# Prologue of the fused attention and MoE kernel: first activation load split in two, first q/k group pipelined by halves with ScalarE copies and DMAs

A Trainium2 kernel in raw Bass, reviewed for correctness before it was run.

## The reference

~~~python
import numpy as np
import jax
import jax.numpy as jnp
def _softmax(x, axis=-1):
    return jax.nn.softmax(x, axis=axis)
def _gelu(x):
    return jax.nn.gelu(x, approximate=True)
def _silu(x):
    return jax.nn.silu(x)
def _sigmoid(x):
    return jax.nn.sigmoid(x)
def _layernorm(x, axis=-1, eps=1e-05):
    m = jnp.mean(x, axis=axis, keepdims=True)
    v = jnp.var(x, axis=axis, keepdims=True)
    return (x - m) / jnp.sqrt(v + eps)
def _scatter_add(tgt, idx, src, axis=0):
    return tgt.at[idx].add(src)
def _segment_sum(src, seg, n):
    return jax.ops.segment_sum(src, seg, n)
kernel_name = 'mk_seq_preln_d1_jaxref_r4_d279df'
def setup_inputs(seed: int=0):
    np.random.seed(seed)
    _w = jnp.asarray
    def _L0_attn_setup():
        import jax, jax.numpy as jnp
        import numpy as np
        N_HEADS = 16
        def _rope_tables(C, d_head):
            i = jnp.arange(d_head // 2, dtype=jnp.float32)
            theta = jnp.power(10000.0, -2.0 * (i - 1.0) / d_head)
            ang = jnp.arange(C, dtype=jnp.float32)[:, None] * theta[None, :]
            return (jnp.cos(ang), jnp.sin(ang))
        def _rotate(t, cos, sin):
            te, to = (t[..., 0::2], t[..., 1::2])
            re = te * cos - to * sin
            ro = te * sin + to * cos
            return jnp.stack([re, ro], axis=-1).reshape(t.shape)
        key = jax.random.key(seed)
        k1, k2, k3 = jax.random.split(key, 3)
        B, C, D = (2, 512, 256)
        x = jax.random.normal(k1, (B, C, D), dtype=jnp.float32)
        Wqkv = jax.random.normal(k2, (D, 3 * D), dtype=jnp.float32) * 0.02
        Wout = jax.random.normal(k3, (D, D), dtype=jnp.float32) * 0.02
        bout = jnp.zeros((D,), dtype=jnp.float32)
        return {'x': x, 'Wqkv': Wqkv, 'Wout': Wout, 'bout': bout}
    _L0_attn_in = _L0_attn_setup()
    def _L0_ffn_setup():
        import jax, jax.numpy as jnp
        import numpy as np
        D_MODEL = 256
        EXPERT_DIM = 128
        N_EXPERTS = 8
        TOP_K = 2
        def _sq_relu(h):
            return jnp.square(jax.nn.relu(h))
        key = jax.random.key(seed)
        ks = jax.random.split(key, 6)
        s = 0.02
        x = jax.random.normal(ks[0], (2, 512, D_MODEL), dtype=jnp.float32)
        Ws1 = jax.random.normal(ks[1], (D_MODEL, EXPERT_DIM), dtype=jnp.float32) * s
        Ws2 = jax.random.normal(ks[2], (EXPERT_DIM, D_MODEL), dtype=jnp.float32) * s
        W1 = jax.random.normal(ks[3], (N_EXPERTS, D_MODEL, EXPERT_DIM), dtype=jnp.float32) * s
        W2 = jax.random.normal(ks[4], (N_EXPERTS, EXPERT_DIM, D_MODEL), dtype=jnp.float32) * s
        Wr = jax.random.normal(ks[5], (D_MODEL, N_EXPERTS), dtype=jnp.float32) * s
        return {'x': x, 'Ws1': Ws1, 'Ws2': Ws2, 'W1': W1, 'W2': W2, 'Wr': Wr}
    _L0_ffn_in = _L0_ffn_setup()
    _d = {'L0_attn_x': _L0_attn_in['x'], 'L0_attn_Wqkv': _L0_attn_in['Wqkv'], 'L0_attn_Wout': _L0_attn_in['Wout'], 'L0_attn_bout': _L0_attn_in['bout'], 'L0_ffn_Ws1': _L0_ffn_in['Ws1'], 'L0_ffn_Ws2': _L0_ffn_in['Ws2'], 'L0_ffn_W1': _L0_ffn_in['W1'], 'L0_ffn_W2': _L0_ffn_in['W2'], 'L0_ffn_Wr': _L0_ffn_in['Wr']}
    _x0 = _d['L0_attn_x']
    _d['L0_attn_x'] = jax.random.normal(jax.random.fold_in(jax.random.key(seed), 1), (8, 1024, 256), dtype=_x0.dtype)
    del _x0
    return _d
def reference(L0_attn_x, L0_attn_Wqkv, L0_attn_Wout, L0_attn_bout, L0_ffn_Ws1, L0_ffn_Ws2, L0_ffn_W1, L0_ffn_W2, L0_ffn_Wr):
    def _L0_attn_ref(x, Wqkv, Wout, bout):
        import jax, jax.numpy as jnp
        import numpy as np
        N_HEADS = 16
        def _rope_tables(C, d_head):
            i = jnp.arange(d_head // 2, dtype=jnp.float32)
            theta = jnp.power(10000.0, -2.0 * (i - 1.0) / d_head)
            ang = jnp.arange(C, dtype=jnp.float32)[:, None] * theta[None, :]
            return (jnp.cos(ang), jnp.sin(ang))
        def _rotate(t, cos, sin):
            te, to = (t[..., 0::2], t[..., 1::2])
            re = te * cos - to * sin
            ro = te * sin + to * cos
            return jnp.stack([re, ro], axis=-1).reshape(t.shape)
        B, C, D = x.shape
        H = N_HEADS
        dh = D // H
        qkv = x @ Wqkv
        q, k, v = jnp.split(qkv, 3, axis=-1)
        q = q.reshape(B, C, H, dh).transpose(0, 2, 1, 3)
        k = k.reshape(B, C, H, dh).transpose(0, 2, 1, 3)
        v = v.reshape(B, C, H, dh).transpose(0, 2, 1, 3)
        cos, sin = _rope_tables(C, dh)
        q_rot = _rotate(q, cos, sin)
        k_rot = _rotate(k, cos, sin)
        scale = 1.0 / jnp.sqrt(jnp.asarray(dh, dtype=x.dtype))
        num = jnp.exp(jnp.einsum('bhqd,bhkd->bhqk', q_rot, k_rot) * scale)
        den = jnp.sum(jnp.exp(jnp.einsum('bhqd,bhkd->bhqk', q, k) * scale), axis=-1, keepdims=True)
        attn = num / den
        causal = jnp.tril(jnp.ones((C, C), dtype=bool))
        attn = jnp.where(causal[None, None], attn, 0.0)
        y = jnp.einsum('bhqk,bhkd->bhqd', attn, v)
        y = y.transpose(0, 2, 1, 3).reshape(B, C, D)
        return y @ Wout + bout
    def _L0_ffn_ref(x, Ws1, Ws2, W1, W2, Wr):
        import jax, jax.numpy as jnp
        import numpy as np
        D_MODEL = 256
        EXPERT_DIM = 128
        N_EXPERTS = 8
        TOP_K = 2
        def _sq_relu(h):
            return jnp.square(jax.nn.relu(h))
        shape = x.shape
        xf = x.reshape(-1, D_MODEL)
        out_shared = _sq_relu(xf @ Ws1) @ Ws2
        logits = xf @ Wr
        top_vals, top_idx = jax.lax.top_k(logits, TOP_K)
        rw = jax.nn.softmax(top_vals.astype(jnp.float32), axis=-1).astype(x.dtype)
        onehot = jax.nn.one_hot(top_idx, N_EXPERTS, dtype=x.dtype)
        prob = jnp.einsum('tk,tke->te', rw, onehot)
        prob = jnp.trunc(prob)
        h = _sq_relu(jnp.einsum('td,edf->tef', xf, W1))
        y = jnp.einsum('tef,efd->ted', h, W2)
        out_routed = jnp.einsum('ted,te->td', y, prob)
        return (out_shared + out_routed).reshape(shape)
    x = L0_attn_x
    x = x + _L0_attn_ref(_layernorm(x, axis=-1), L0_attn_Wqkv, L0_attn_Wout, L0_attn_bout)
    x = x + _L0_ffn_ref(_layernorm(x, axis=-1), L0_ffn_Ws1, L0_ffn_Ws2, L0_ffn_W1, L0_ffn_W2, L0_ffn_Wr)
    return x
_drawn_inputs = setup_inputs
def setup_inputs(seed=0):
    import zlib
    import numpy as np
    out = dict(_drawn_inputs(seed))
    spreads = {'L0_attn_bout': (0.0, 0.1)}
    factors = {}
    for name, (base, spread) in spreads.items():
        noise = np.random.default_rng([zlib.crc32(name.encode()), seed]).standard_normal(out[name].shape)
        drawn = base * np.exp(spread * noise) if base else spread * noise
        out[name] = jnp.asarray(drawn.astype(out[name].dtype))
    for name, factor in factors.items():
        out[name] = (out[name] * factor).astype(out[name].dtype)
    return out
~~~

## The kernel before

This version passed the check below.

Parts that the change does not touch are left out, as marked.

~~~python
import concourse.bass as bass
from concourse import mybir
from contextlib import ExitStack
import numpy as np
F32 = mybir.dt.float32
BF16 = mybir.dt.bfloat16
I32 = mybir.dt.int32
ALU = mybir.AluOpType
ACT = mybir.ActivationFunctionType
AXIS_X = mybir.AxisListType.X
B, C, D = 8, 1024, 256
H, DH = 16, 16
HG = 4
G = H // HG
P = 128
NB = C // P
KC = D // P
E, F = 8, 128
HALF = C // 2
PARTS, TERMS = 3, 6
ROWS = TERMS * DH
EPS = 1e-5
SCALE = 1.0 / DH ** 0.5
RING = 3
Q_TERMS = (0, 0, 0, 1, 1, 2)
K_TERMS = (0, 1, 2, 0, 1, 0)
FILLS = 2 * TERMS
CHUNKS = [
# ... lines 29 to 34 left out
DIAGONALS = {2: [(0, 2, 512), (640, 1, 0)], 3: [(0, 2, 512), (768, 1, 0)], 4: [(0, 2, 384)]}
MASKS = {c: len(d) * HG for c, d in DIAGONALS.items()}
MASKS_UNIT = sum(MASKS.values())
ORDER = [5, (0,), 1, (1,), 8, (2,), 7, (3,), 4, (4,), 7]
# ... lines 39 to 46 left out
STEPS = unit_steps()
NSTEP = len(STEPS)
LAST_STEP = {c: max(s for s, x in enumerate(STEPS) if x[:2] == ("num", c)) for c in range(5)}
FIRST_DEN = next(s for s, x in enumerate(STEPS) if x[0] == "den")
FIRST_NUM = next(s for s, x in enumerate(STEPS) if x[0] == "num")
PIECES = [(0, 0), (0, 1), (1, 0), (1, 1), (2, 0), (2, 1), (2, 2), (3, 1), (3, 0), (3, 2), (4, 0), (4, 1)]
PV_STEPS = [
# ... lines 54 to 58 left out
PV_AT = [dict(zip(steps, PIECES)) for steps in PV_STEPS]
CHUNK_END = [(0, 1), (1, 1), (2, 2), (3, 2), (4, 1)]
Y_FIRST, Y_LAST = [(0, 0), (3, 0)], [(3, 1), (4, 1)]
TAKE_Y = [47, 42, 40, 39]
LOW_LAG = 3
RECIPROCALS = (27, 27, 20, 27)
SIDE = [
# ... lines 66 to 76 left out
IN_TWO = {("v", 0), ("v", 1), ("v", 2), ("v", 3), ("qk", 0), ("qk", 2)}
FFN = [("up", 0), ("up", 1), ("down", 0), ("up", 2), ("down", 1), ("up", 3), ("down", 2), ("down", 3)]
PAIR_OF = (1, 1, 0, 0)
LAST_TILES = [("route", 0), ("ffn", 0), ("ffn", 1), ("route", 1), ("ffn", 2), ("ffn", 3), ("route", 2),
              ("ffn", 4), ("ffn", 5), ("ffn", 6), ("ffn", 7)]
TILES = {"v": 4, "xt": 4, "qk": 4 * G, "norm": 4, "acc": 8, "t2": 4, "route": 3, "ffn": 8, "gen": 12 * E}
STATS2 = (1, 20)
STATS1 = {(1, 47): 0, (2, 7): 1, (2, 11): 2, (2, 14): 3, (2, 48): 4}
COPY = (1, 22)
GAP = (2, 2)
BRANCH = (3, 34)
# ... lines 88 to 91 left out
def block(nc, x, w_qkv, w_out, b_out, ws1, ws2, w1, w2, wr, cos_in, sin_in, out):
    x_v = x.rearrange("b (n p) d -> b p n d", p=P)
    out_v = out.rearrange("b (n p) d -> b p n d", p=P)
    scratch = nc.dram_tensor("qk_parts", (2, PARTS, 2, DH * HG, C), BF16, kind="Internal").ap()
    with ExitStack() as ctx:
        def sb(name, shape, dt=F32):
            return ctx.enter_context(nc.sbuf_tensor(name, shape, dt))
        def ps(name, shape):
            return ctx.enter_context(nc.psum_tensor(name, shape, F32))
        def sem(name):
            return ctx.enter_context(nc.semaphore(name))
# ... lines 103 to 145 left out
        routed_i = sb("routed_i", [1, 1], I32)
        gate = sb("gate", [P, 2 * P])
        w1_now = sb("w1_now", [P, KC, F])
        w2_now = sb("w2_now", [P, D])
        scores = ps("scores", [P, RING, 2 * HALF])
        y_ps = ps("y_ps", [P, HALF])
        side = ps("side", [P, HALF])[:, :]
        loaded = sem("loaded")
        tables_loaded = sem("tables_loaded")
        more_loaded = sem("more_loaded")
        consts = sem("consts")
        weights_ready = sem("weights_ready")
        x_loaded = sem("x_loaded")
        plain_sent = sem("plain_sent")
        rot_sent = sem("rot_sent")
        plain_stacked = [sem("plain_stacked0"), sem("plain_stacked1")]
        rot_stacked = [sem("rot_stacked0"), sem("rot_stacked1")]
        out_sent = sem("out_sent")
        scores_ready = sem("scores_ready")
        exp_done = sem("exp_done")
        masked = sem("masked")
        chunk_used = sem("chunk_used")
        y_ready = sem("y_ready")
        y_taken = sem("y_taken")
        spread_ready = sem("spread_ready")
# ... lines 171 to 176 left out
        middle_ready = sem("middle_ready")
        low_ready = sem("low_ready")
        x_acc_used = sem("x_acc_used")
        x_copied = sem("x_copied")
        gap_ready = sem("gap_ready")
        gap_exped = sem("gap_exped")
        weight_ready = sem("weight_ready")
        hidden_ready = sem("hidden_ready")
        routed_ready = sem("routed_ready")
        expert_loaded = sem("expert_loaded")
        gate_ready = sem("gate_ready")
        out_ready = sem("out_ready")
        program = ctx.enter_context(nc.Block())
        MORE_LOADS = 13
        held = {e: sem(f"held_{e}") for e in ("sp", "pool", "pe", "dve")}
        def at1(b, per, k):
            return b * per + k + 1
        def score_tile(n):
            return scores[:, n % RING, :]
        def bank(n):
            n %= 2 * RING
            return scores[:, n // 2, n % 2 * HALF:(n % 2 + 1) * HALF]
        def at(b, per, k):
            return b * per + k
        stage = probs[:, 0, 0, 0:KC * 2 * D].rearrange("p (k n) -> p k n", k=KC)
        @program.sync
        def _(sp):
            w_qkv_v = w_qkv.rearrange("(k p) n -> p k n", p=P)
            sp.dma_start(x_in[:, :, :], x_v[0]).then_inc(x_loaded, 16)
            sp.dma_start(stage, w_qkv_v[:, :, 0:2 * D]).then_inc(loaded, 16)
            sp.dma_start(cos_sb[:, :], cos_in).then_inc(tables_loaded, 16)
            sp.dma_start(sin_sb[:, :], sin_in).then_inc(tables_loaded, 16)
            sp.dma_start(w_v[:, :, :], w_qkv_v[:, :, 2 * D:3 * D]).then_inc(more_loaded, 16)
            wo_v = w_out.rearrange("(p a j d) n -> a j d p n", p=2, a=2, j=HG)
            for a in range(2):
                for j in range(HG):
                    sp.dma_start(w_o[32 * j + DH * a:32 * j + DH * (a + 1), :, :], wo_v[a, j]).then_inc(more_loaded, 16)
            sp.dma_start(bias[:, :], b_out.rearrange("(a n) -> a n", a=1).to_broadcast([P, D])).then_inc(more_loaded, 16)
            sp.dma_start(ws1_sb[:, :, :], ws1.rearrange("(k p) f -> p k f", p=P)).then_inc(more_loaded, 16)
            sp.dma_start(ws2_sb[:, :], ws2).then_inc(more_loaded, 16)
            sp.dma_start(wr_sb[:, :, 0:E], wr.rearrange("(k p) e -> p k e", p=P)).then_inc(more_loaded, 16)
            def send_parts(b, g):
                parity = g % 2
                for half in range(2):
                    for kind, sent, stacked in ((0, plain_sent, plain_stacked), (1, rot_sent, rot_stacked)):
                        if half == 0 and not (isinstance(b, int) and b == 0 and g == 0):
                            sp.wait_ge(stacked[1 - parity], at(b, 2 * FILLS * 16, (g + parity) // 2 * FILLS * 16))
                            sp.sem_inc(held["sp"], 1)
                        sp.wait_ge(low_ready, at(b, 16, 4 * g + 2 * half + kind + 1))
                        sp.sem_inc(held["sp"], 1)
                        sp.dma_start(scratch[kind, :, :, :, half * HALF:(half + 1) * HALF].rearrange("c s r t -> (s r) c t"),
                                     parts[:, kind, :, :]).then_inc(sent, 16)
                        if half == 1:
                            if kind == 0 and not (isinstance(b, int) and b == 0 and g < 2):
                                sp.wait_ge(scores_ready, at(b, G * NSTEP, (g - 1) * NSTEP))
                                sp.sem_inc(held["sp"], 1)
                            fill_stacks(b, g, kind, sent, stacked)
            def fill_stacks(b, g, kind, sent, stacked):
                parity = g % 2
                sp.wait_ge(sent, at(b, 8 * 16, 2 * 16 * (g + 1)))
                sp.sem_inc(held["sp"], 1)
                src = scratch[kind].rearrange("c s (d h) t -> c s d (h t)", h=HG)
                for a, terms in enumerate((Q_TERMS, K_TERMS)):
                    for term, part in enumerate(terms):
                        sp.dma_start(stack[term:ROWS:TERMS, parity, kind, a, :], src[part, a]).then_inc(stacked[parity], 16)
            def batch(b, first, last):
                for g in range(G):
# ... lines 244 to 247 left out
                    if g == 1 and not last:
                        sp.wait_ge(x_copied, at(b, 1, 1))
                        sp.sem_inc(held["sp"], 1)
                        sp.dma_start(x_in[:, :, :], x_v[b + 1]).then_inc(x_loaded, 16)
                if not first:
                    for pair in range(G):
                        send_out(b - 1, pair)
            def send_out(b, g):
                sp.wait_ge(out_ready, at(b, G, g + 1))
                sp.sem_inc(held["sp"], 1)
                sp.wait_ge(taken["gen"], at1(b, TILES["gen"], TILES["gen"]))
                sp.sem_inc(held["sp"], 1)
                sp.dma_start(out_v[b][:, 2 * g:2 * g + 2, :], x_mid[:, 2 * g:2 * g + 2, :]).then_inc(out_sent, 16)
            sp.sem_inc(out_sent, 1)
            send_parts(0, 0)
            batch(0, True, False)
            with sp.Fori(1, B - 1) as b:
                batch(b, False, False)
            batch(B - 1, False, True)
            for g in range(G):
                send_out(B - 1, g)
            sp.wait_ge(out_sent, at1(B, 16 * G, 0))
        @program.gpsimd
        def _(pool):
            nc.gpsimd.memset(ones[:, :], 1.0).then_inc(consts, 1)
            nc.gpsimd.memset(wr_sb[:, :, E:32], 0.0).then_inc(consts, 1)
            nc.gpsimd.memset(ident[:, :], 0.0).then_inc(consts, 1)
            nc.gpsimd.memset(swap[:, :], 0.0).then_inc(consts, 1)
            nc.gpsimd.memset(v_sb[:, :, :, :, :], 0.0).then_inc(consts, 1)
            pool.wait_ge(consts, 5)
            swap_v = swap[:, :].rearrange("p (u w v) -> p w u v", w=2, v=HG)
            for w in range(2):
# ... lines 280 to 284 left out
            def mask(b, g, c):
                for j in range(HG):
                    step = LAST_STEP[c] - (HG - 1 - j if c < 4 else 1 - j // 2)
                    pool.wait_ge(exp_done, at(b, G * NSTEP, g * NSTEP + step + 1))
                    pool.sem_inc(held["pool"], 1)
                    for col, n, stride in DIAGONALS[c]:
# ... lines 291 to 296 left out
                        nc.gpsimd.affine_select(out=v, in_=v, compare_op=ALU.is_ge, fill=0.0, base=0,
                                                pattern=pattern, channel_multiplier=-1).then_inc(masked, 1)
            def low_part(b, g, t):
                if t % 2 == 0:
                    pool.wait_ge(raw_ready, at(b, 8, 2 * g + t // 2 + 1))
                    nc.gpsimd.tensor_tensor(rot[:, :], raw[:, :], cos_sb[:, t // 2 * HALF:(t // 2 + 1) * HALF], ALU.mult)
                pool.wait_ge(middle_ready, at(b, 16, 4 * g + t + 1))
                nc.gpsimd.tensor_tensor(parts[:, t % 2, 2, :], rest[:, :], parts[:, t % 2, 1, :], ALU.subtract
                                        ).then_inc(low_ready, 1)
            def load_experts(b):
                pool.wait_ge(routed_ready, at(b, 1, 1))
                pool.sem_inc(held["pool"], 1)
                count = pool.value_load(routed_i[0:1, 0:1], min_val=0, max_val=C)
                with pool.If(count > 0):
                    with pool.Fori(0, E) as e:
                        pool.wait_ge(taken["gen"], at1(b, TILES["gen"], 0) + e * 12)
                        pool.sem_inc(held["pool"], 1)
                        pool.dma_start(w1_now[:, :, :], w1[bass.ds(e, 1)].rearrange("e (k p) f -> p (e k) f", p=P)
                                       ).then_inc(expert_loaded, 16)
                        pool.dma_start(w2_now[:, :], w2[bass.ds(e, 1)].rearrange("e f d -> f (e d)")
                                       ).then_inc(expert_loaded, 16)
                with pool.Else():
                    pool.sem_inc(expert_loaded, 32 * E)
            def batch(b, first, last):
                for g in range(G):
                    for s in range(NSTEP):
                        if (g, s) == COPY:
                            if not first:
                                pool.wait_ge(x_acc_used, at(b, 1, 0))
                            else:
                                pool.wait_ge(x_loaded, 16)
                            nc.gpsimd.tensor_tensor(x_acc[:, :, :], x_in[:, :, :],
                                                    bias[:, :].unsqueeze(1).to_broadcast([P, NB, D]), ALU.add
                                                    ).then_inc(x_copied, 1)
                        for c in DIAGONALS:
                            if s == LAST_STEP[c] + 1:
                                mask(b, g, c)
                        kind, t = SIDE[g].get(s - LOW_LAG, ("none", 0))
                        if kind == "qk" and runs("qk", g, first, last):
                            b1, g1 = (b, g + 1) if g < G - 1 else (b + 1, 0)
                            low_part(b1, g1, t)
                        if (g, s) == BRANCH and not first:
                            load_experts(b - 1)
            pool.wait_ge(loaded, 16)
            for k in range(KC):
                for g in range(G):
                    for a in range(2):
                        src = stage[:, k, a * D + g * HG * DH:a * D + (g + 1) * HG * DH].rearrange("p (h d) -> p d h", d=DH)
                        dst = w_qk[:, k, g, a * HG * DH:(a + 1) * HG * DH].rearrange("p (d h) -> p d h", h=HG)
                        last = nc.gpsimd.tensor_copy(dst, src)
            last.then_inc(weights_ready, 1)
            pool.wait_ge(tables_loaded, 32)
            for t in range(4):
                low_part(0, 0, t)
            pool.wait_ge(more_loaded, 16 * MORE_LOADS)
            batch(0, True, False)
            with pool.Fori(1, B - 1) as b:
                batch(b, False, False)
            batch(B - 1, False, True)
            load_experts(B - 1)
        @program.scalar
        def _(act):
            def batch(b, first):
                for g in range(G):
                    for s, step in enumerate(STEPS):
                        act_step(b, first, g, s, step)
                        if (g, s) == GAP and not first:
                            exp_gap(b - 1)
            def act_step(b, first, g, s, step):
                n = g * NSTEP + s
                act.wait_ge(scores_ready, at(b, G * NSTEP, n + 1))
                src = score_tile(n)
                if step[0] == "den":
                    _, j, i = step
                    if s == FIRST_DEN and not (first and g < 2):
                        act.wait_ge(den_used, at(b, G, g - 1))
                    nc.scalar.activation(src, src, ACT.Exp, scale=SCALE,
                                         accum_out=den[:, g % 2, i, j:j + 1]).then_inc(exp_done, 1)
# ... lines 375 to 377 left out
                if j == 0 and not (first and chunk < 2):
                    act.wait_ge(chunk_used, at(b, 5 * G, chunk - 1))
                if j == 0 and first and chunk < 2:
                    act.wait_ge(weights_ready, 1)
                if c < 4:
                    nc.scalar.activation(probs[:, chunk % 2, j, :], src, ACT.Exp, scale=SCALE).then_inc(exp_done, 1)
                else:
                    nc.scalar.activation(probs[:, chunk % 2, j:j + 2, 0:HALF], src.rearrange("p (a n) -> p a n", a=2),
                                         ACT.Exp, scale=SCALE).then_inc(exp_done, 1)
            def exp_gap(b):
                act.wait_ge(gap_ready, at(b, 1, 1))
                nc.scalar.activation(gap_exp[:, :], gap[:, :], ACT.Exp).then_inc(gap_exped, 1)
            batch(0, True)
            with act.Fori(1, B) as b:
                batch(b, False)
            exp_gap(B - 1)
        @program.tensor
        def _(pe):
            pe.wait_ge(consts, 8)
            def scores_step(b, first, g, s, step):
                n = g * NSTEP + s
                if n >= RING:
                    pe.wait_ge(exp_done, at(b, G * NSTEP, n - RING + 1))
                elif not first:
                    user = max(m for m in range(G * NSTEP) if m % RING == n)
# ... lines 403 to 443 left out
            def v_tile(b, t, i):
# ... lines 445 to 447 left out
                if i == 1:
                    mm.then_inc(full["v"], 1)
            def xt_tile(b, t, side=side):
                pe.wait_ge(xn_ready, at(b, 4, t + 1))
                for k in range(KC):
                    for i in range(2):
                        mm = nc.tensor.transpose(side[:, (2 * k + i) * P:(2 * k + i + 1) * P], xn[:, t % 2, i, k * P:(k + 1) * P],
                                                 ident[:, :])
                mm.then_inc(full["xt"], 1)
            def qk_tile(b, g, t, k, side=side):
                half = t // 2
                if t % 2 == 0:
                    if t == 0 and k == 0 and g == 0:
                        pe.wait_ge(taken["xt"], at(b, 4, 4))
                    mm = nc.tensor.matmul(side, w_qk[:, k, g, :], xnt[:, k, half * HALF:(half + 1) * HALF],
                                          start=k == 0, stop=k == KC - 1)
                    if k == 0:
                        return
                else:
                    pe.wait_ge(low_ready, at(b, 16, 4 * g + t))
                    for i in range(PARTS):
                        mm = nc.tensor.matmul(side, swap[:, :], parts[:, 0, i, :], start=i == 0, stop=i == PARTS - 1)
                mm.then_inc(full["qk"], 1)
            def norm_tile(b, pair, t, side=side):
                pe.wait_ge(spread_ready, at(b, 4, 2 * pair + t + 1))
                for i in range(NB // 2):
                    mm = nc.tensor.transpose(side[:, i * P:(i + 1) * P], spread[t][:, i * P:(i + 1) * P], ident[:, :])
                mm.then_inc(full["norm"], 1)
            def acc_tile(b, pair, t, side=side):
                if t == 0:
# ... lines 478 to 505 left out
            def ffn_tile(b, t, side=side):
# ... lines 507 to 511 left out
                else:
                    pe.wait_ge(hidden_ready, at(b, 4, pair + 1))
                    for i in range(2):
                        mm = nc.tensor.matmul(side[:, i * D:(i + 1) * D], hidden2[:, pair % 2, i * P:(i + 1) * P], ws2_sb[:, :],
                                              start=True, stop=True)
                mm.then_inc(full["ffn"], 1)
            def experts(b, before=()):
                pe.wait_ge(routed_ready, at(b, 1, 1))
                pe.sem_inc(held["pe"], 1)
                count = pe.value_load(routed_i[0:1, 0:1], min_val=0, max_val=C)
                with pe.If(count > 0):
# ... lines 523 to 525 left out
                    with pe.Fori(0, E) as e:
# ... lines 527 to 529 left out
                        for pair in range(4):
                            pe.wait_ge(gate_ready, at(b, 4 * E, pair + 1) + e * 4)
                            pe.wait_ge(taken["gen"], base + 3 * pair)
                            for i in range(2):
                                mm = nc.tensor.transpose(side[:, i * P:(i + 1) * P], gate[:, i * P:(i + 1) * P], ident[:, :])
                            mm.then_inc(full["gen"], 1)
                            pe.wait_ge(taken["gen"], base + (3 * pair + 1))
                            for k in range(KC):
                                mm = nc.tensor.matmul(side[:, 0:2 * P], w1_now[:, k, :], xn2t[:, k, 2 * pair * P:2 * (pair + 1) * P],
                                                      start=k == 0, stop=k == KC - 1)
                            mm.then_inc(full["gen"], 1)
                            pe.wait_ge(taken["gen"], base + (3 * pair + 2))
                            for i in range(2):
                                mm = nc.tensor.matmul(side[:, i * D:(i + 1) * D], hidden[:, i * P:(i + 1) * P], w2_now[:, :],
                                                      start=True, stop=True)
                            mm.then_inc(full["gen"], 1)
                with pe.Else():
                    pe.sem_inc(full["gen"], TILES["gen"])
# ... lines 548 to 582 left out
            def batch(b, first, last):
                before = [("qk", b, 3)] + ([] if first else [("ffn", b - 2, TILES["ffn"] - 1), ("gen", b - 2, TILES["gen"] - 1)])
                for g in range(G):
                    parity = g % 2
                    for s, step in enumerate(STEPS):
                        if s == FIRST_DEN:
                            pe.wait_ge(plain_stacked[parity], at(b, 2 * FILLS * 16, (g // 2 + 1) * FILLS * 16))
                        if s == FIRST_NUM:
                            pe.wait_ge(rot_stacked[parity], at(b, 2 * FILLS * 16, (g // 2 + 1) * FILLS * 16))
                        scores_step(b, first, g, s, step)
                        if s in PV_AT[g]:
                            heads_step(b, first, g, s)
                        before = side_step(b, first, last, g, s, before)
                        if (g, s) == BRANCH and not first:
                            experts(b - 1, before)
                            before = before + [("gen", b - 1, TILES["gen"] - 1)]
            for t in range(4):
                xt_tile(0, t, bank(t))
            pe.wait_ge(weights_ready, 1)
            for t in range(4):
                for k in range(KC if t % 2 == 0 else 1):
                    qk_tile(0, 0, t, k, bank(4 + t))
            pe.wait_ge(more_loaded, 16 * MORE_LOADS)
            pe.wait_ge(taken["qk"], 4)
            batch(0, True, False)
            with pe.Fori(1, B - 1) as b:
                batch(b, False, False)
            batch(B - 1, False, True)
            last = B - 1
            for t in range(2):
                norm_tile(last, 1, t, bank(t))
            for t in range(4):
                acc_tile(last, 1, t, bank(2 + t))
            for t in range(4):
                t2_tile(last, t, bank(t))
            pe.wait_ge(taken["t2"], at(last, 4, 4))
# ... lines 619 to 626 left out
        def _(dve):
            def settle():
                dve.drain()
            def inverse_root(n, var, result):
# ... lines 631 to 637 left out
                for i in range(3):
# ... lines 639 to 643 left out
                    settle()
            def block_stats(src, t):
                for i in (2 * t, 2 * t + 1):
                    nc.vector.bn_stats(stats[:, i, :], src[:, i, :])
            def layernorm_stats(which):
# ... lines 649 to 652 left out
                inverse_root(NB, mean_var[:, which, :, 1], rstd[:, which, :])
            def layernorm(src, which, t, ready):
                for i in range(2):
                    blk = 2 * t + i
# ... lines 657 to 659 left out
            def v_tile(b, first, t):
                if t == 0 and not first:
                    dve.wait_ge(chunk_used, at(b, 5 * G, 0))
                dve.wait_ge(full["v"], at(b, 4, t + 1))
                for a in range(2):
                    src = side.rearrange("p (i q a c) -> p i q a c", i=2, a=2, c=HG * DH)[:, :, :, a, :]
# ... lines 666 to 669 left out
                last.then_inc(taken["v"], 1)
            def xt_tile(b, t, side=side):
                dve.wait_ge(full["xt"], at(b, 4, t + 1))
                nc.vector.tensor_copy(xnt[:, :, 2 * t * P:(2 * t + 2) * P], side.rearrange("p (k n) -> p k n", k=KC)
                                      ).then_inc(taken["xt"], 1)
                if t < 2:
                    layernorm(x_in, 0, t + 2, xn_ready)
            def split(kind, src):
                nc.vector.tensor_copy(parts[:, kind, 0, :], src)
                settle()
                nc.vector.tensor_tensor(rest[:, :], src, parts[:, kind, 0, :], ALU.subtract)
            def middle(kind):
                settle()
                nc.vector.tensor_copy(parts[:, kind, 1, :], rest[:, :]).then_inc(middle_ready, 1)
            def qk_tile(b, g, t, very_first, side=side):
                half = t // 2
                cols = slice(half * HALF, (half + 1) * HALF)
                dve.wait_ge(full["qk"], at(b, 16, 4 * g + t + 1))
                if not (very_first and half == 0):
                    dve.wait_ge((plain_sent, rot_sent)[t % 2], at(b, 8 * 16, 16 * (2 * g + half)))
                if t % 2 == 0:
                    if not (very_first and t == 0):
                        dve.wait_ge(low_ready, at(b, 16, 4 * g + t))
                    nc.vector.tensor_copy(raw[:, :], side).then_inc(taken["qk"], 1)
                    dve.drain().then_inc(raw_ready, 1)
                    split(0, raw[:, :])
                    middle(0)
                else:
                    dve.wait_ge(low_ready, at(b, 16, 4 * g + t))
                    nc.vector.tensor_tensor(rest[:, :], side, sin_sb[:, cols], ALU.mult).then_inc(taken["qk"], 1)
                    settle()
                    nc.vector.tensor_tensor(rot[:, :], rot[:, :], rest[:, :], ALU.add)
                    settle()
                    split(1, rot[:, :])
                    middle(1)
# ... lines 705 to 716 left out
            def take_y(b, g, t):
# ... lines 718 to 724 left out
                else:
                    nc.vector.tensor_tensor(y, y_ps[:, :], y, ALU.add).then_inc(y_taken, 1)
                settle()
            def norm_tile(b, pair, t, side=side):
                dve.wait_ge(full["norm"], at(b, 4, 2 * pair + t + 1))
                y = y_sb[:, pair, (1 - t) * HALF:(2 - t) * HALF]
                nc.vector.tensor_tensor(y, side, y, ALU.mult).then_inc(taken["norm"], 1)
            def acc_tile(b, pair, t, side=side):
                if pair == 0 and t == 0:
# ... lines 734 to 736 left out
                blocks = slice(2 * t, 2 * t + 2)
                dve.wait_ge(full["acc"], at(b, 8, 4 * pair + t + 1))
                src = side.rearrange("p (i d) -> p i d", i=2)
                into = x_mid if pair else x_acc
                nc.vector.tensor_tensor(into[:, blocks, :], src, x_acc[:, blocks, :], ALU.add).then_inc(taken["acc"], 1)
                if pair:
                    if t == 3:
# ... lines 744 to 747 left out
            def t2_tile(b, t, side=side):
                dve.wait_ge(full["t2"], at(b, 4, t + 1))
                nc.vector.tensor_copy(xn2t[:, :, 2 * t * P:(2 * t + 2) * P], side.rearrange("p (k n) -> p k n", k=KC)
                                      ).then_inc(taken["t2"], 1)
                if t < 2:
                    layernorm(x_mid, 1, t + 2, xn2_ready)
            def route_tile(b, t, side=side):
                dve.wait_ge(full["route"], at(b, TILES["route"], t + 1))
                if t == 0:
                    nc.vector.tensor_copy(logits_t[:, :], side[:, 0:2 * P]).then_inc(taken["route"], 1)
# ... lines 758 to 761 left out
                else:
                    nc.vector.tensor_reduce(routed[:, :], side[0:1, 0:NB], AXIS_X, ALU.add).then_inc(taken["route"], 1)
                    settle()
                    nc.vector.tensor_copy(routed_i[:, :], routed[:, :]).then_inc(routed_ready, 1)
                if t == 1:
# ... lines 767 to 769 left out
                    settle()
                    nc.vector.tensor_tensor(gap[:, :], top[:, :, 1], top[:, :, 0], ALU.subtract).then_inc(gap_ready, 1)
            def route(b):
                dve.wait_ge(gap_exped, at(b, 1, 1))
# ... lines 774 to 778 left out
            def ffn_tile(b, t, side=side):
                what, pair = FFN[t]
                dve.wait_ge(full["ffn"], at(b, TILES["ffn"], t + 1))
                if what == "up":
                    h = hidden2[:, pair % 2, :]
                    nc.vector.tensor_scalar(h, side[:, 0:2 * P], 0.0, None, ALU.max).then_inc(taken["ffn"], 1)
                    settle()
                    nc.vector.tensor_tensor(h, h, h, ALU.mult).then_inc(hidden_ready, 1)
                else:
                    y = x_mid[:, 2 * pair:2 * pair + 2, :]
# ... lines 789 to 791 left out
            def experts(b):
# ... lines 793 to 795 left out
                with dve.If(count > 0):
# ... lines 797 to 800 left out
                    with dve.Fori(0, E) as e:
                        base = at(b, TILES["gen"], 0) + e * 12
                        for pair in range(4):
# ... lines 804 to 807 left out
                            settle()
                            dve.wait_ge(full["gen"], base + (3 * pair + 1))
                            nc.vector.tensor_copy(gate[:, :], side[:, 0:2 * P]).then_inc(taken["gen"], 1)
                            settle()
                            dve.wait_ge(full["gen"], base + (3 * pair + 2))
                            nc.vector.scalar_tensor_tensor(hidden2[:, 0, :], side[:, 0:2 * P], 0.0, gate[:, :], ALU.max, ALU.mult)
                            settle()
                            nc.vector.tensor_tensor(hidden[:, :], hidden2[:, 0, :], hidden2[:, 0, :], ALU.mult
                                                    ).then_inc(taken["gen"], 1)
                            dve.wait_ge(full["gen"], base + (3 * pair + 3))
                            x = x_mid[:, 2 * pair:2 * pair + 2, :]
                            nc.vector.tensor_tensor(x, side.rearrange("p (i d) -> p i d", i=2), x, ALU.add
# ... lines 820 to 825 left out
            def batch(b, first, last):
                for g in range(G):
                    b0, g0 = (b, g - 1) if g else (b - 1, G - 1)
                    for s in range(NSTEP):
# ... lines 830 to 840 left out
                        if (g, s) in STATS1 and not last:
                            t0 = STATS1[g, s]
                            if t0 == 0:
                                dve.wait_ge(x_loaded, at(b, 16, 32))
                            if t0 < 4:
                                block_stats(x_in, t0)
                            else:
                                layernorm_stats(0)
                                for t0 in range(2):
                                    layernorm(x_in, 0, t0, xn_ready)
                        if s == TAKE_Y[g]:
                            take_y(b, g, 0)
                        if kind == "v":
                            v_tile(b, first, t)
                        elif kind == "xt":
                            xt_tile(b + 1, t)
                        elif kind == "qk":
                            b1, g1 = (b, g + 1) if g < G - 1 else (b + 1, 0)
                            qk_tile(b1, g1, t, False)
                        elif kind == "norm":
                            norm_tile(b - PAIR_OF[g], PAIR_OF[g], t)
                        elif kind == "acc":
                            acc_tile(b - PAIR_OF[g], PAIR_OF[g], t)
                        elif kind == "t2":
                            t2_tile(b - 1, t)
                        elif kind == "route":
                            if t == 2:
                                route(b - 1)
                            route_tile(b - 1, t)
                        elif kind == "ffn":
                            ffn_tile(b - 1, t)
                        if (g, s) == BRANCH and not first:
                            experts(b - 1)
                    take_y(b, g, 1)
            dve.sem_inc(taken["ffn"], 1)
            dve.sem_inc(taken["gen"], 1)
            dve.wait_ge(x_loaded, 16)
            for t in range(4):
                block_stats(x_in, t)
            layernorm_stats(0)
            for t in range(2):
                layernorm(x_in, 0, t, xn_ready)
            for t in range(4):
                xt_tile(0, t, bank(t))
            dve.wait_ge(tables_loaded, 32)
            for t in range(4):
                qk_tile(0, 0, t, True, bank(4 + t))
            batch(0, True, False)
            with dve.Fori(1, B - 1) as b:
                batch(b, False, False)
            batch(B - 1, False, True)
            last_b = B - 1
            reciprocals(last_b, G - 1)
            spread_reciprocals()
            for t in range(2):
                norm_tile(last_b, 1, t, bank(t))
            for t in range(4):
                acc_tile(last_b, 1, t, bank(2 + t))
            layernorm_stats(1)
# ... lines 900 to 908 left out
_INS = ['L0_attn_x', 'L0_attn_Wqkv', 'L0_attn_Wout', 'L0_attn_bout', 'L0_ffn_Ws1', 'L0_ffn_Ws2', 'L0_ffn_W1',
# ... lines 910 to 918 left out
def kernel(**inputs):
# ... lines 920 to 925 left out
    for name in _INS:
        a = _np.ascontiguousarray(inputs[name])
        arrays[f"in_{name}"] = a
        args.append(nc.dram_tensor(f"in_{name}", a.shape, _mybir.dt.from_np(a.dtype), kind="ExternalInput").ap())
    for name, a in zip(("cos", "sin"), rope_tables()):
        arrays[f"in_{name}"] = a
        args.append(nc.dram_tensor(f"in_{name}", a.shape, _mybir.dt.from_np(a.dtype), kind="ExternalInput").ap())
    args.append(nc.dram_tensor("out_0", (B, C, D), _mybir.dt.float32, kind="ExternalOutput").ap())
# ... lines 934 to 937 left out
~~~

## The change

The change shortens the start-up before the first score step. The first activation load is split in two so that statistics begin on the first half, and ScalarE takes over evacuating the transposes and the raw q/k tiles from PSUM. Both halves of the plain q/k are split into bf16 parts before the rotated ones, with `y_sb`, idle at that point, lent as the second half's `raw`, `rot` and `rest`. Stack fills and one part transfer are shared between the SP and ACT queues, and the semaphore totals at entry to `batch(0, ...)` stay as they were.

~~~diff
--- before.py
+++ after.py
@@ -154,8 +154,9 @@
         tables_loaded = sem("tables_loaded")
         more_loaded = sem("more_loaded")
         consts = sem("consts")
         weights_ready = sem("weights_ready")
+        x_first = sem("x_first")
         x_loaded = sem("x_loaded")
         plain_sent = sem("plain_sent")
         rot_sent = sem("rot_sent")
         plain_stacked = [sem("plain_stacked0"), sem("plain_stacked1")]
@@ -185,8 +186,11 @@
         routed_ready = sem("routed_ready")
         expert_loaded = sem("expert_loaded")
         gate_ready = sem("gate_ready")
         out_ready = sem("out_ready")
+        raw_of = [raw[:, :], y_sb[:, 0, 0:HALF]]
+        rot_of = [rot[:, :], y_sb[:, 0, HALF:C]]
+        rest_of = [rest[:, :], y_sb[:, 1, 0:HALF]]
         program = ctx.enter_context(nc.Block())
         MORE_LOADS = 13
         held = {e: sem(f"held_{e}") for e in ("sp", "pool", "pe", "dve")}
         def at1(b, per, k):
@@ -201,9 +205,10 @@
         stage = probs[:, 0, 0, 0:KC * 2 * D].rearrange("p (k n) -> p k n", k=KC)
         @program.sync
         def _(sp):
             w_qkv_v = w_qkv.rearrange("(k p) n -> p k n", p=P)
-            sp.dma_start(x_in[:, :, :], x_v[0]).then_inc(x_loaded, 16)
+            sp.dma_start(x_in[:, 0:NB // 2, :], x_v[0][:, 0:NB // 2, :]).then_inc(x_first, 16)
+            sp.dma_start(x_in[:, NB // 2:NB, :], x_v[0][:, NB // 2:NB, :]).then_inc(x_loaded, 16)
             sp.dma_start(stage, w_qkv_v[:, :, 0:2 * D]).then_inc(loaded, 16)
             sp.dma_start(cos_sb[:, :], cos_in).then_inc(tables_loaded, 16)
             sp.dma_start(sin_sb[:, :], sin_in).then_inc(tables_loaded, 16)
             sp.dma_start(w_v[:, :, :], w_qkv_v[:, :, 2 * D:3 * D]).then_inc(more_loaded, 16)
@@ -257,10 +262,22 @@
                 sp.sem_inc(held["sp"], 1)
                 sp.wait_ge(taken["gen"], at1(b, TILES["gen"], TILES["gen"]))
                 sp.sem_inc(held["sp"], 1)
                 sp.dma_start(out_v[b][:, 2 * g:2 * g + 2, :], x_mid[:, 2 * g:2 * g + 2, :]).then_inc(out_sent, 16)
+            def first_parts(kind, half, sent):
+                sp.dma_start(scratch[kind, :, :, :, half * HALF:(half + 1) * HALF].rearrange("c s r t -> (s r) c t"),
+                             parts[:, half, :, :]).then_inc(sent, 16)
             sp.sem_inc(out_sent, 1)
-            send_parts(0, 0)
+            for half in range(2):
+                sp.wait_ge(low_ready, half + 1)
+                first_parts(0, half, plain_sent)
+            sp.wait_ge(plain_sent, 32)
+            src = scratch[0].rearrange("c s (d h) t -> c s d (h t)", h=HG)
+            for term, part in enumerate(Q_TERMS):
+                sp.dma_start(stack[term:ROWS:TERMS, 0, 0, 0, :], src[part, 0]).then_inc(plain_stacked[0], 16)
+            sp.wait_ge(low_ready, 4)
+            first_parts(1, 1, rot_sent)
+            fill_stacks(0, 0, 1, rot_sent, rot_stacked)
             batch(0, True, False)
             with sp.Fori(1, B - 1) as b:
                 batch(b, False, False)
             batch(B - 1, False, True)
@@ -323,8 +340,9 @@
                         if (g, s) == COPY:
                             if not first:
                                 pool.wait_ge(x_acc_used, at(b, 1, 0))
                             else:
+                                pool.wait_ge(x_first, 16)
                                 pool.wait_ge(x_loaded, 16)
                             nc.gpsimd.tensor_tensor(x_acc[:, :, :], x_in[:, :, :],
                                                     bias[:, :].unsqueeze(1).to_broadcast([P, NB, D]), ALU.add
                                                     ).then_inc(x_copied, 1)
@@ -345,10 +363,16 @@
                         dst = w_qk[:, k, g, a * HG * DH:(a + 1) * HG * DH].rearrange("p (d h) -> p d h", h=HG)
                         last = nc.gpsimd.tensor_copy(dst, src)
             last.then_inc(weights_ready, 1)
             pool.wait_ge(tables_loaded, 32)
-            for t in range(4):
-                low_part(0, 0, t)
+            for n in range(4):
+                half = n % 2
+                if n < 2:
+                    pool.wait_ge(raw_ready, half + 1)
+                    nc.gpsimd.tensor_tensor(rot_of[half], raw_of[half], cos_sb[:, half * HALF:(half + 1) * HALF], ALU.mult)
+                pool.wait_ge(middle_ready, n + 1)
+                nc.gpsimd.tensor_tensor(parts[:, half, 2, :], rest_of[half], parts[:, half, 1, :], ALU.subtract
+                                        ).then_inc(low_ready, 1)
             pool.wait_ge(more_loaded, 16 * MORE_LOADS)
             batch(0, True, False)
             with pool.Fori(1, B - 1) as b:
                 batch(b, False, False)
@@ -386,8 +410,21 @@
                                          ACT.Exp, scale=SCALE).then_inc(exp_done, 1)
             def exp_gap(b):
                 act.wait_ge(gap_ready, at(b, 1, 1))
                 nc.scalar.activation(gap_exp[:, :], gap[:, :], ACT.Exp).then_inc(gap_exped, 1)
+            for t in range(4):
+                act.wait_ge(full["xt"], t + 1)
+                nc.scalar.activation(xnt[:, :, 2 * t * P:(2 * t + 2) * P], bank(t).rearrange("p (k n) -> p k n", k=KC),
+                                     ACT.Copy).then_inc(taken["xt"], 1)
+            for half in range(2):
+                act.wait_ge(full["qk"], half + 1)
+                nc.scalar.activation(raw_of[half], bank(4 + half), ACT.Copy).then_inc(raw_ready, 1)
+            act.wait_ge(plain_sent, 32)
+            src = scratch[0].rearrange("c s (d h) t -> c s d (h t)", h=HG)
+            for term, part in enumerate(K_TERMS):
+                act.dma_start(stack[term:ROWS:TERMS, 0, 0, 1, :], src[part, 1]).then_inc(plain_stacked[0], 16)
+            act.wait_ge(low_ready, 3)
+            act.dma_start(scratch[1, :, :, :, 0:HALF].rearrange("c s r t -> (s r) c t"), parts[:, 0, :, :]).then_inc(rot_sent, 16)
             batch(0, True)
             with act.Fori(1, B) as b:
                 batch(b, False)
             exp_gap(B - 1)
@@ -598,12 +635,18 @@
                             before = before + [("gen", b - 1, TILES["gen"] - 1)]
             for t in range(4):
                 xt_tile(0, t, bank(t))
             pe.wait_ge(weights_ready, 1)
-            for t in range(4):
-                for k in range(KC if t % 2 == 0 else 1):
-                    qk_tile(0, 0, t, k, bank(4 + t))
+            for t in (0, 2):
+                for k in range(KC):
+                    qk_tile(0, 0, t, k, bank(4 + t // 2))
+            for half in range(2):
+                pe.wait_ge(low_ready, half + 1)
+                for i in range(PARTS):
+                    mm = nc.tensor.matmul(bank(half), swap[:, :], parts[:, half, i, :], start=i == 0, stop=i == PARTS - 1)
+                mm.then_inc(full["qk"], 1)
             pe.wait_ge(more_loaded, 16 * MORE_LOADS)
+            pe.wait_ge(raw_ready, 2)
             pe.wait_ge(taken["qk"], 4)
             batch(0, True, False)
             with pe.Fori(1, B - 1) as b:
                 batch(b, False, False)
@@ -680,17 +723,15 @@
                 nc.vector.tensor_tensor(rest[:, :], src, parts[:, kind, 0, :], ALU.subtract)
             def middle(kind):
                 settle()
                 nc.vector.tensor_copy(parts[:, kind, 1, :], rest[:, :]).then_inc(middle_ready, 1)
-            def qk_tile(b, g, t, very_first, side=side):
+            def qk_tile(b, g, t):
                 half = t // 2
                 cols = slice(half * HALF, (half + 1) * HALF)
                 dve.wait_ge(full["qk"], at(b, 16, 4 * g + t + 1))
-                if not (very_first and half == 0):
-                    dve.wait_ge((plain_sent, rot_sent)[t % 2], at(b, 8 * 16, 16 * (2 * g + half)))
+                dve.wait_ge((plain_sent, rot_sent)[t % 2], at(b, 8 * 16, 16 * (2 * g + half)))
                 if t % 2 == 0:
-                    if not (very_first and t == 0):
-                        dve.wait_ge(low_ready, at(b, 16, 4 * g + t))
+                    dve.wait_ge(low_ready, at(b, 16, 4 * g + t))
                     nc.vector.tensor_copy(raw[:, :], side).then_inc(taken["qk"], 1)
                     dve.drain().then_inc(raw_ready, 1)
                     split(0, raw[:, :])
                     middle(0)
@@ -855,9 +896,9 @@
                         elif kind == "xt":
                             xt_tile(b + 1, t)
                         elif kind == "qk":
                             b1, g1 = (b, g + 1) if g < G - 1 else (b + 1, 0)
-                            qk_tile(b1, g1, t, False)
+                            qk_tile(b1, g1, t)
                         elif kind == "norm":
                             norm_tile(b - PAIR_OF[g], PAIR_OF[g], t)
                         elif kind == "acc":
                             acc_tile(b - PAIR_OF[g], PAIR_OF[g], t)
@@ -873,19 +914,39 @@
                             experts(b - 1)
                     take_y(b, g, 1)
             dve.sem_inc(taken["ffn"], 1)
             dve.sem_inc(taken["gen"], 1)
-            dve.wait_ge(x_loaded, 16)
+            dve.wait_ge(x_first, 16)
             for t in range(4):
+                if t == 2:
+                    dve.wait_ge(x_loaded, 16)
                 block_stats(x_in, t)
             layernorm_stats(0)
-            for t in range(2):
+            for t in range(4):
+                if t >= 2:
+                    dve.wait_ge(full["xt"], t - 1)
                 layernorm(x_in, 0, t, xn_ready)
-            for t in range(4):
-                xt_tile(0, t, bank(t))
+            def first_split(half, src):
+                nc.vector.tensor_copy(parts[:, half, 0, :], src)
+                settle()
+                nc.vector.tensor_tensor(rest_of[half], src, parts[:, half, 0, :], ALU.subtract)
+                settle()
+                nc.vector.tensor_copy(parts[:, half, 1, :], rest_of[half]).then_inc(middle_ready, 1)
+            for half in range(2):
+                dve.wait_ge(raw_ready, half + 1)
+                first_split(half, raw_of[half])
             dve.wait_ge(tables_loaded, 32)
-            for t in range(4):
-                qk_tile(0, 0, t, True, bank(4 + t))
+            for half in range(2):
+                dve.wait_ge(full["qk"], half + 3)
+                dve.wait_ge(low_ready, half + 1)
+                nc.vector.tensor_tensor(rest_of[half], bank(half), sin_sb[:, half * HALF:(half + 1) * HALF], ALU.mult
+                                        ).then_inc(taken["qk"], 2)
+                settle()
+                nc.vector.tensor_tensor(rot_of[half], rot_of[half], rest_of[half], ALU.add)
+                settle()
+                dve.wait_ge(plain_sent, 16 * (half + 1))
+                first_split(half, rot_of[half])
+            dve.wait_ge(rot_sent, 32)
             batch(0, True, False)
             with dve.Fori(1, B - 1) as b:
                 batch(b, False, False)
             batch(B - 1, False, True)
~~~

## The check

The check is the build for the chip, then a run in the instruction-level simulator with its race detector on. The run must end, and the outputs must be finite and agree with the reference within bounds. The ways it can end:

A. it passes
B. a data race: two accesses to the same memory (SBUF, PSUM or DRAM) that nothing orders, a PSUM bank conflict among them
C. a semaphore race: a wait that different increments can meet, or an increment or clear that is not ordered with a wait and can change what the wait sees
D. deadlock or hang: instructions wait on each other for ever, whether the build finds the cycle, the simulator stops, or the run times out
E. NaN or inf turns up in an output or on the way
F. wrong values: finite, but they differ from the reference by more than the check allows
G. a read of memory that was never written or still holds another tile's data, or an access out of bounds
H. the build refuses the kernel: no space, an operand or instruction that the hardware rules do not allow, or a check of the builder such as low-precision accumulation
I. the chip stops the program with an error

## The review, before the run

**Least trusted: `plain_sent` in the new DVE loop.** `parts[:, half]` now holds plain half `half` and is later overwritten with rotated half `half`.
- The guard before the overwrite is `dve.wait_ge(plain_sent, 16 * (half + 1))`. For half 0 that means `plain_sent >= 16`.
- SP issues both plain transfers on this one semaphore. It runs `sp.wait_ge(low_ready, half + 1)` then `first_parts(0, half, plain_sent)`, with no wait on `plain_sent` between them.
- The second transfer needs only `low_ready >= 2`. That comes from Pool after DVE's `first_split(1, raw_of[1])`, which DVE finishes before it enters the rotated loop.
- So both transfers can be in flight when DVE waits for 16. Nothing orders the second after the first, or after DVE's wait.
- Each transfer is 128 x 3 x 512 bf16, 384 KiB, or about 3 µs. The second is issued a few vector operations after the first, so an overlap is plausible.
- The Trainium skill's page "DMA: Bandwidth & Descriptors" says a DMA's 16 counts come from engines that finish independently. Two DMAs in flight on one semaphore can therefore pass an intermediate threshold before the first has landed, and one queue gives no FIFO completion.
- The wait for 16 can thus be met by a mixture of increments. `first_split(0, rot_of[0])` may then overwrite `parts[:, 0]` while the first transfer still reads it.

The old code did not have this overlap. There, the plain transfer of half 1 depended on a `low_ready` that came after DVE's wait for half 0. The new input load uses a separate `x_first` and avoids the same problem. The half 1 wait for 32 is a total and is sound.

**Other semaphore counts**
- `x_first` 16 and `x_loaded` 16: DVE reads blocks 0–3 after the first and 4–7 after the second. The later wait `at(b, 16, 32)` is unchanged.
- `full["qk"]`: 1 and 2 from the projections, 3 and 4 from the swap matmuls. ACT waits 1, 2; DVE waits 3, 4.
- `taken["qk"]`: two increments of 2 make 4. An increment of 2 on a compute instruction is unusual beside the visible increments of 1, so a small refusal risk remains.
- `raw_ready` 2, `middle_ready` 4 and `low_ready` 4 match the bases used for group 1 (3, 5, 5).
- `plain_stacked[0]`: 6 fills from SP and 6 from ACT, 192 in all, waited only as a total. `rot_stacked[0]` gets 12 from SP.
- `rot_sent`: one DMA from ACT and one from SP, waited only at 32.

**PSUM**
- Transposes use banks 0–3. The PE wait `taken["xt"] >= 4` precedes their reuse by the swap matmuls in banks 0 and 1.
- Projections use banks 4 and 5. `pe.wait_ge(raw_ready, 2)` covers ACT's reads before score tile 2 overwrites them.
- `taken["qk"] >= 4` covers DVE's reads of banks 0 and 1. Engines overlap only in different banks.

**SBUF reuse**
- `xn` has two slots. Layernorm t=2 waits for `full["xt"] >= 1` and t=3 for `>= 2`, which is right.
- `rest_of[half]` is rewritten after `low_ready >= half + 1`, so Pool's read is over.
- `rot_of[half]` is written by Pool before that same increment.
- PE's reads of the plain parts end before `full["qk"] >= half + 3`.
- The `y_sb` loans end by `low_ready` 4. DVE's `rot_sent >= 32` reaches it through SP, before `take_y` writes.
- `parts` is free for group 1 through that same `rot_sent` wait.

**DRAM scratch:** both queues wait for `plain_sent >= 32` before reading. Group 1 waits for the full 192 before overwriting.

**Deadlock:** the chain from load through layernorm, transpose, ACT copy, projection, raw, split, low, swap and rotated split has no back edge.

**Numerics and shapes:** the products, split order and half indices are unchanged. ACT Copy carries fp32, and each source and destination shape matches the old DVE copy.

Chances: A 27%, B 8%, C 55%, D 2%, E 1%, F 2%, G 1%, H 3%, I 1%.
Forecast: C.

## The result

The version failed with a semaphore race.

~~~text
SemaphoreRace: DVE (I-7482) waits for semaphore $107 plain_sent >= 16, which can be met by SP (I-72) (incremented it to 16) and also by SP (I-74) (incremented it to 32): on hardware the wait may pass after either.
~~~

## The repair

A later version passed the same check. Against the failing version:

~~~diff
--- before.py
+++ after.py
@@ -151,18 +151,19 @@
         y_ps = ps("y_ps", [P, HALF])
         side = ps("side", [P, HALF])[:, :]
         loaded = sem("loaded")
         tables_loaded = sem("tables_loaded")
         more_loaded = sem("more_loaded")
         consts = sem("consts")
         weights_ready = sem("weights_ready")
         x_first = sem("x_first")
         x_loaded = sem("x_loaded")
+        first_sent = [sem("first_sent0"), sem("first_sent1")]
         plain_sent = sem("plain_sent")
         rot_sent = sem("rot_sent")
         plain_stacked = [sem("plain_stacked0"), sem("plain_stacked1")]
         rot_stacked = [sem("rot_stacked0"), sem("rot_stacked1")]
         out_sent = sem("out_sent")
         scores_ready = sem("scores_ready")
         exp_done = sem("exp_done")
         masked = sem("masked")
         chunk_used = sem("chunk_used")
@@ -263,20 +264,22 @@
                 sp.wait_ge(taken["gen"], at1(b, TILES["gen"], TILES["gen"]))
                 sp.sem_inc(held["sp"], 1)
                 sp.dma_start(out_v[b][:, 2 * g:2 * g + 2, :], x_mid[:, 2 * g:2 * g + 2, :]).then_inc(out_sent, 16)
             def first_parts(kind, half, sent):
                 sp.dma_start(scratch[kind, :, :, :, half * HALF:(half + 1) * HALF].rearrange("c s r t -> (s r) c t"),
                              parts[:, half, :, :]).then_inc(sent, 16)
             sp.sem_inc(out_sent, 1)
             for half in range(2):
                 sp.wait_ge(low_ready, half + 1)
-                first_parts(0, half, plain_sent)
-            sp.wait_ge(plain_sent, 32)
+                first_parts(0, half, first_sent[half])
+            for half in range(2):
+                sp.wait_ge(first_sent[half], 16)
+            sp.sem_inc(plain_sent, 32)
             src = scratch[0].rearrange("c s (d h) t -> c s d (h t)", h=HG)
             for term, part in enumerate(Q_TERMS):
                 sp.dma_start(stack[term:ROWS:TERMS, 0, 0, 0, :], src[part, 0]).then_inc(plain_stacked[0], 16)
             sp.wait_ge(low_ready, 4)
             first_parts(1, 1, rot_sent)
             fill_stacks(0, 0, 1, rot_sent, rot_stacked)
             batch(0, True, False)
             with sp.Fori(1, B - 1) as b:
                 batch(b, False, False)
@@ -412,19 +415,20 @@
                 act.wait_ge(gap_ready, at(b, 1, 1))
                 nc.scalar.activation(gap_exp[:, :], gap[:, :], ACT.Exp).then_inc(gap_exped, 1)
             for t in range(4):
                 act.wait_ge(full["xt"], t + 1)
                 nc.scalar.activation(xnt[:, :, 2 * t * P:(2 * t + 2) * P], bank(t).rearrange("p (k n) -> p k n", k=KC),
                                      ACT.Copy).then_inc(taken["xt"], 1)
             for half in range(2):
                 act.wait_ge(full["qk"], half + 1)
                 nc.scalar.activation(raw_of[half], bank(4 + half), ACT.Copy).then_inc(raw_ready, 1)
-            act.wait_ge(plain_sent, 32)
+            for half in range(2):
+                act.wait_ge(first_sent[half], 16)
             src = scratch[0].rearrange("c s (d h) t -> c s d (h t)", h=HG)
             for term, part in enumerate(K_TERMS):
                 act.dma_start(stack[term:ROWS:TERMS, 0, 0, 1, :], src[part, 1]).then_inc(plain_stacked[0], 16)
             act.wait_ge(low_ready, 3)
             act.dma_start(scratch[1, :, :, :, 0:HALF].rearrange("c s r t -> (s r) c t"), parts[:, 0, :, :]).then_inc(rot_sent, 16)
             batch(0, True)
             with act.Fori(1, B) as b:
                 batch(b, False)
             exp_gap(B - 1)
@@ -937,19 +941,19 @@
             dve.wait_ge(tables_loaded, 32)
             for half in range(2):
                 dve.wait_ge(full["qk"], half + 3)
                 dve.wait_ge(low_ready, half + 1)
                 nc.vector.tensor_tensor(rest_of[half], bank(half), sin_sb[:, half * HALF:(half + 1) * HALF], ALU.mult
                                         ).then_inc(taken["qk"], 2)
                 settle()
                 nc.vector.tensor_tensor(rot_of[half], rot_of[half], rest_of[half], ALU.add)
                 settle()
-                dve.wait_ge(plain_sent, 16 * (half + 1))
+                dve.wait_ge(first_sent[half], 16)
                 first_split(half, rot_of[half])
             dve.wait_ge(rot_sent, 32)
             batch(0, True, False)
             with dve.Fori(1, B - 1) as b:
                 batch(b, False, False)
             batch(B - 1, False, True)
             last_b = B - 1
             reciprocals(last_b, G - 1)
             spread_reciprocals()
~~~

## Which parts matter

Each of these was run through the same check:

- only the part of the repair at lines 160 to 160 (from `plain_sent = sem("plain_sent")`) of the failing version: failed with a semaphore race, as before
- the repair without its part at lines 272 to 273 (from `first_parts(0, half, plain_sent)`) of the failing version: deadlocked ("DeadlockException: Deadlock detected! / simulate(): machine quiescent with 8 timeline(s) still parked — deadlock: /   core 0 I-1768: parked on SemWait { wait: SyncWait { sync_type: semaphore, id: 107, ant_name: Some("first_sent0"), wait_mode: sem_ge_imm, wait_value: Some(16), wait_reg: None }, receive_overhead_ns: 4 }")
- the repair without its part at lines 421 to 421 (from `act.wait_ge(plain_sent, 32)`) of the failing version: passed the check
- the repair without its part at lines 946 to 946 (from `dve.wait_ge(plain_sent, 16 * (half + 1))`) of the failing version: passed the check

## Why

**The fault.** In the new SP prologue both plain transfers count on one semaphore:

`for half in range(2):`
`sp.wait_ge(low_ready, half + 1)`
`first_parts(0, half, plain_sent)`

Each carries `.then_inc(sent, 16)`, so `plain_sent` goes from 0 to 16 to 32. SP does not wait on `plain_sent` between the two. Its first wait on it is `sp.wait_ge(plain_sent, 32)`, after both have been issued.

The second transfer needs only `low_ready >= 2`. Pool gives that after DVE's `first_split(1, raw_of[1])`, which DVE completes before its rotated loop. The issue of the second transfer therefore does not depend on DVE's wait in that loop.

In the rotated loop, `dve.wait_ge(plain_sent, 16 * (half + 1))` asks for 16 when `half` is 0. No other DVE wait on `plain_sent` in the code shown asks for 16. The later `qk_tile` calls start at `g` = 1, where `16 * (2 * g + half)` is at least 32. So DVE (I-7482) is the half 0 wait.

Nothing else shown increments `plain_sent` before it reaches 32. SP (I-72) and SP (I-74) are therefore the two transfers of that loop. The tool says that on hardware the wait may pass after either.

The old prologue kept the same intermediate threshold safe. Its `qk_tile` waited for `plain_sent >= 16` before it produced the half 1 parts, so the second transfer could not be issued until that wait had passed. Computing both plain halves first removed that order.

**What the repair does.** Each transfer gets its own semaphore through `first_parts(0, half, first_sent[half])`. SP waits for 16 on each of the two and then runs `sp.sem_inc(plain_sent, 32)`. `plain_sent` now goes from 0 to 32 in one step, after both transfers have landed. The total of 32 that later waits are based on is kept.

**Which lines matter.**
- The declaration of `first_sent` alone failed as before. It is needed only so that the other lines can use it.
- The SP part at lines 272 to 273 is the cure. Without it the program deadlocked. In code order, the ACT and DVE waits on `first_sent` remain, but no instruction increments it. The instruction shown is parked on `first_sent0` at 16.
- The ACT part at line 421 is not needed. With `act.wait_ge(plain_sent, 32)` kept, the check passed, and 32 was already the total of both transfers in the failing version.
- The DVE part at line 946 is not needed either, although it is the line the tool named. With the old wait kept, `plain_sent >= 16` can be met only by the single increment of 32. DVE then waits for both transfers before it overwrites half 0. The new `first_sent[half]` wait lets DVE wait only for the transfer that reads that half.

This is a real cure: DVE can no longer reach the overwrite of `parts[:, 0]` before the transfer reading it has landed.

The smallest repair the runs point to is the declaration plus the SP part, with both old waits kept. Each of the other two parts was left out singly and the check passed; leaving out both together was not run.

**Not settled.** No run shows whether `parts` would really have been overwritten too early. The deadlock message does not name the engine of I-1768. No run gives the time that either form of the DVE wait costs.

## On a chip

It could do harm: the Trainium skill's page "DMA: Bandwidth & Descriptors" states that a DMA's counts come from engines that finish independently, and that two DMAs in flight on one semaphore can satisfy an intermediate wait before the first has landed. By the code, DVE would then write rotated parts into `parts[:, 0]` while the first plain transfer may still be reading it, so wrong plain q/k could reach `scratch[0]`. No chip run is shown, and how often the two transfers would overlap is not known.

## The review in hindsight

The review forecast C and named the wait the tool reported. The deciding step was to ask what the second transfer waits for: "The second transfer needs only `low_ready >= 2`", with "no wait on `plain_sent` between them". It then checked that the `low_ready` chain does not pass through DVE's wait, so a threshold of 16 out of 32 was ambiguous.

The comparison with the old prologue made the case firm. There the half 1 data came after DVE's wait for half 0, so the same threshold was safe.

The review was also right to separate intermediate waits from totals. It called the half 1 wait for 32 sound because 32 is the total, and the tool's report names only the wait for 16. Its small doubt about the increment of 2 on `taken["qk"]` was unfounded, since that line is still in the repaired version.

## What to carry to other kernels

When a change reorders stages so that two DMAs counting on one semaphore can be in flight together, look again at every wait on that semaphore below the total. For each such wait, check what keeps the later DMA from being issued before the earlier one has landed; in the old prologue it was the wait itself, and an unchanged threshold can lose that order. Give each transfer its own semaphore, or raise the shared count in one step once all have landed. The repair here did both, and with it each of the two old waits, kept singly, passed the check, the line the tool named among them.
